# A change to a kernel

A Trainium2 kernel in Tile for eight cores. Each change is traced through the code before it is run; then its result is given, and at the end why.

## The inputs

From the reference program:

~~~python
kernel_name = 'mk_sandwich_d1_jaxref_r8_f1924f'
~~~

The reference program's inputs, by name, type and shape, before any split over the cores:

~~~text
L0_attn_x: bfloat16 [2, 1024, 128]
L0_attn_W_attn: bfloat16 [128, 384]
L0_attn_b_attn: bfloat16 [384]
L0_attn_W_proj: bfloat16 [128, 128]
L0_attn_b_proj: bfloat16 [128]
L0_ffn_Wqkv: bfloat16 [6, 128, 3072]
L0_ffn_q_scale: bfloat16 [6, 64]
L0_ffn_k_scale: bfloat16 [6, 64]
L0_ffn_Wo: bfloat16 [6, 1024, 128]
L0_ffn_ln_g: bfloat16 [6, 128]
L0_ffn_ln_b: bfloat16 [6, 128]
L0_ffn_W1: bfloat16 [6, 128, 682]
L0_ffn_b1: bfloat16 [6, 682]
L0_ffn_W2: bfloat16 [6, 341, 128]
L0_ffn_b2: bfloat16 [6, 128]
~~~

## The kernel

This version passes the check below. Lines that stand in the diff are not repeated here, as marked.

~~~python
import numpy as np
import ml_dtypes
import concourse.bass as bass
import concourse.tile as tile
from concourse import mybir
F32 = mybir.dt.float32
BF16 = mybir.dt.bfloat16
ACT = mybir.ActivationFunctionType
ALU = mybir.AluOpType
NL = 6
# ... lines 11 to 23 stand in the diff
    cols = np.arange(C0, END)
    col = cols.astype(np.float64) - 384.0
    half = np.arange(0, 64, 2, dtype=np.float64)
    inv = 1.0 / 10000.0 ** (half / 64)
    fr = col[None, :] * inv[:, None]
    base = (half + 0.4 * 64) / (1.4 * 64)
    sc = base[:, None] ** (col[None, :] / 16.0)
# ... lines 31 to 37 stand in the diff
    j = np.arange(128)[:, None]
    i = np.arange(96)[None, :]
# ... lines 40 to 54 stand in the diff
        m, m0 = ok.copy(), ok.copy()
        if first:
            m &= ~((i >= 1) & (j < 33))
            m0 &= ~(j < 32)
        per[c, :, :96] = np.where(m, 0.0, NEG)
# ... lines 60 to 434 stand in the diff
~~~

## The check

Each version is built for the chip and then run in the instruction-level simulator with its race detector on. The run must end, and the outputs must be finite and agree with the reference within bounds. A version can fail by a data race, a semaphore race, a deadlock, NaN or inf, wrong values, a read of memory that it has not written, or a refusal by the build. The simulator fills memory that was never written with NaN and refuses most reads of bytes that still belong to an earlier tile. Tile gives a tile its slot at its first write; tiles of one tag take their slots in the order in which the code first writes them, while other ready work may be reordered; a deadlock over slots is found when the kernel is built.

## Change 1, to the kernel above

~~~diff
--- before.py
+++ after.py
@@ -11,13 +11,16 @@
 END = 512
 OWN = 256
 C0 = 222
+PADE = 528
 NEG = -1.0e30
-RS = 65536.0
 QB = [(431, 512), (351, 431), (255, 351)]
 KB = [(399, 512), (319, 399), (223, 319)]
 FA = (352, 512)
 FB = (256, 352)
 EXP_SET = "natural_log_exp_and_others"
+GELU_SET = "gelu_and_others"
+NBANK = 7
+SOLVE = {'tol': 60, 'pen': (600, 100, 0), 'lat': 150, 'off': {'p2.0': 11172, 'p2.1': 6005, 'A': -643}}
 def input_shard_spec():
     return {}
 def _host_consts():
@@ -31,7 +34,7 @@
     cos, sin = np.cos(fr), np.sin(fr)
     tab = np.stack([np.tile(t, (4, 1)) for t in (cos * sc, sin * sc, cos / sc, sin / sc)], 1)
     p = np.arange(128)
-    hm = (p[:, None] // 8 == np.arange(16)[None, :]).astype(np.float64)
+    hm = ((p[:, None] // 8) % 4 == np.arange(4)[None, :]).astype(np.float64)
     ident = np.eye(128)
     cen = np.eye(128) - 1.0 / 128
     ones = np.full((128, 128), 1.0 / 128)
@@ -40,15 +43,10 @@
     d = i + 32 - j
     ok = (d >= 0) & (d <= 32)
     band = np.where(ok, 0.0, NEG)
-    z = np.zeros((128, 256))
-    z[p, 128 + 4 * (p // 32)] = 1.0
-    sel = np.zeros((128, 4, 128))
-    for h in range(16):
-        b, g = h // 4, h % 4
-        sel[h, g, 32 * b:32 * b + 32] = 1.0
+    blk = (p[:, None] // 32 == p[None, :] // 32).astype(np.float64)
     e0 = np.zeros((128, 160))
     e0[0] = 1.0
-    bfc = np.concatenate([ident, cen, ones, band, z, sel.reshape(128, 512), e0, hm, tab.reshape(128, -1)], 1)
+    bfc = np.concatenate([ident, band, hm, cen, ones, blk, e0, tab.reshape(128, -1)], 1)
     per = np.zeros((8, 128, 194))
     for c in range(8):
         first = c in (0, 4)
@@ -60,375 +58,282 @@
         per[c, :, 96:192] = np.where(m0, 0.0, NEG)
         per[c, :, 192] = 0.0 if first else 1.0
     return bfc.astype(ml_dtypes.bfloat16), per.astype(ml_dtypes.bfloat16)
+def _true_max(tc, ins, out, c_bf, c_per):
+    nc = tc.nc
+    V, A, G, PE, SP = nc.vector, nc.scalar, nc.gpsimd, nc.tensor, nc.sync
+    mm = PE.matmul
+    pools = []
+    def pool(**kw):
+        g = tc.tile_pool(**kw)
+        pools.append(g)
+        return g.__enter__()
+    cp = pool(name="sconst", bufs=1)
+    ap = pool(name="sact", bufs=2)
+    wp = pool(name="swts", bufs=1)
+    pp = pool(name="sps", bufs=1, space=bass.MemoryType.PSUM)
+    def ps(tag, shape=(128, 512), dt=F32):
+        return pp.tile(list(shape), dt, tag="s" + tag, name="s" + tag, bufs={"proj": 3, "S": 1, "T": 1, "O": 1}[tag])
+    cb = cp.tile([128, c_bf.shape[1]], BF16, name="scb")
+    SP.dma_start(out=cb[:], in_=c_bf[:, :])
+    per = cp.tile([128, 8, 194], BF16, name="sper")
+    SP.dma_start(out=per[:], in_=c_per.rearrange("e p f -> p e f"))
+    ident, band, hm, cen, ones, blk = (cb[:, a:b] for a, b in ((0, 128), (128, 224), (224, 228), (228, 356), (356, 484), (484, 612)))
+    tab = cb[:, 772:772 + 4 * 290].rearrange("p (k t) -> p k t", k=4)
+    wa = cp.tile([128, 384], BF16, name="swa")
+    SP.dma_start(out=wa[:], in_=ins["L0_attn_W_attn"][:, :])
+    wpj = cp.tile([128, 128], BF16, name="swpj")
+    SP.dma_start(out=wpj[:], in_=ins["L0_attn_W_proj"][:, :])
+    bab = cp.tile([128, 4], BF16, name="sbab")
+    SP.dma_start(out=bab[:, 0:3], in_=ins["L0_attn_b_attn"].rearrange("(k p) -> p k", p=128))
+    SP.dma_start(out=bab[:, 3:4], in_=ins["L0_attn_b_proj"].rearrange("(k p) -> p k", p=128))
+    epsb = cp.tile([128, 1], F32, name="sepsb")
+    V.memset(epsb[:], 1e-5)
+    XP = cp.tile([128, 2304], F32, name="sXP")
+    X1 = cp.tile([128, 2048], F32, name="sX1")
+    V.memset(XP[:, 0:256], 0.0)
+    bias0 = cp.tile([128, 4], F32, name="sbias0")
+    V.tensor_copy(bias0[:], bab[:])
+    pb = ps("proj")
+    mm(pb[:, 0:1], lhsT=wpj[:], rhs=bab[:, 2:3], start=True, stop=True)
+    V.tensor_tensor(out=bias0[:, 3:4], in0=pb[:, 0:1], in1=bias0[:, 3:4], op=ALU.add)
+    def ln_T(src, T):
+        xc = ps("proj")
+        mm(xc[:, :T], lhsT=cen, rhs=src, start=True, stop=True)
+        sq = ap.tile([128, 288], BF16, name="slnsq")
+        A.activation(sq[:, :T], xc[:, :T], ACT.Square)
+        var = ps("proj")
+        mm(var[:, :T], lhsT=ones, rhs=sq[:, :T], start=True, stop=True)
+        rs = ap.tile([128, 288], F32, name="slnrs")
+        A.activation(rs[:, :T], var[:, :T], ACT.Ln, bias=epsb[:])
+        A.activation(rs[:, :T], rs[:, :T], ACT.Exp, scale=-0.5)
+        return xc, rs
+    def probs(S, nq, nk, scale):
+        mx = ap.tile([128, 4], F32, name="smx")
+        V.tensor_reduce(out=mx[:nq], in_=S[:nq, :, :nk], op=ALU.max, axis=mybir.AxisListType.X)
+        V.tensor_scalar(out=mx[:nq], in0=mx[:nq], scalar1=-scale, scalar2=None, op0=ALU.mult)
+        p = ap.tile([128, 4, 128], F32, name="sp")
+        for g in range(4):
+            A.activation(p[:nq, g, :nk], S[:nq, g, :nk], ACT.Exp, scale=scale, bias=mx[:nq, g:g + 1])
+        L = ap.tile([128, 4], F32, name="sL")
+        V.tensor_reduce(out=L[:nq], in_=p[:nq, :, :nk], op=ALU.add, axis=mybir.AxisListType.X)
+        V.reciprocal(L[:nq], L[:nq])
+        pb_ = ap.tile([128, 4, 128], BF16, name="spb")
+        V.tensor_tensor(out=pb_[:nq, :, :nk], in0=p[:nq, :, :nk], in1=L[:nq, :, None].broadcast_to([nq, 4, nk]), op=ALU.mult)
+        pt = ps("T", (128, 4, 128), BF16)
+        for g in range(4):
+            PE.transpose(pt[:nk, g, :nq], pb_[:nq, g, :nk], ident[:nq, :nq])
+        pT = ap.tile([128, 4, 128], BF16, name="spT")
+        V.tensor_copy(pT[:nk, :, :nq], pt[:nk, :, :nq])
+        return pT
+    def scores(msk, nq, nk):
+        S = ps("S", (128, 4, 128))
+        for g in range(4):
+            mm(S[:nq, g, :nk], lhsT=msk[:nk, :nq], rhs=ident[:nk, :nk], start=(g == 0), stop=False)
+        return S
+    x_flat = ins["L0_attn_x"].rearrange("b t c -> (b t) c")
+    with tc.For_i(0, 8) as r:
+        pl = ap.tile([128, 194], BF16, name="spl")
+        V.tensor_copy(pl[:], per[:, bass.ds(r, 1), :].rearrange("p o f -> p (o f)"))
+        xt = ap.tile([128, 3, 128], BF16, name="sxt")
+        SP.dma_start(out=xt[:, 0:2, :], in_=x_flat[bass.ds(r * 256, 256), :].rearrange("(a p) c -> p a c", p=128))
+        SP.dma_start(out=xt[0:32, 2, :], in_=x_flat[bass.ds(((r + 7) % 8) * 256 + 224, 32), :])
+        st = ap.tile([128, 6], F32, name="sst")
+        mv = ap.tile([128, 2], F32, name="smv")
+        rs0 = ap.tile([128, 1], F32, name="srs0")
+        xn = ap.tile([128, 3, 128], BF16, name="sxn")
+        xnT = ap.tile([128, 288], BF16, name="sxnT")
+        x1 = ap.tile([128, 256], F32, name="sx1")
+        px = ps("T", (128, 2, 288), BF16)
+        for a, n in enumerate((128, 128, 32)):
+            V.bn_stats(out=st[:n], in_=xt[:n, a, :])
+            V.bn_aggr(out=mv[:n], in_=st[:n])
+            A.activation(rs0[:n], mv[:n, 1:2], ACT.Ln, bias=epsb[:n])
+            A.activation(rs0[:n], rs0[:n], ACT.Exp, scale=-0.5)
+            V.tensor_scalar(out=xn[:n, a, :], in0=xt[:n, a, :], scalar1=mv[:n, 0:1], scalar2=rs0[:n], op0=ALU.subtract, op1=ALU.mult)
+            o = (32, 160, 0)[a]
+            PE.transpose(px[:, 0, o:o + n], xn[:n, a, :], ident[:n, :n])
+            if a < 2:
+                PE.transpose(px[:, 1, o:o + n], xt[:n, a, :], ident[:n, :n])
+        V.tensor_copy(xnT[:], px[:, 0, :])
+        V.tensor_copy(x1[:], px[:, 1, 32:288])
+        qT = ap.tile([128, 288], BF16, name="sqT")
+        kT = ap.tile([128, 288], BF16, name="skT")
+        for i, dst in enumerate((qT, kT)):
+            pq = ps("proj")
+            mm(pq[:, :288], lhsT=wa[:, 128 * i:128 * i + 128], rhs=xnT[:], start=True, stop=True)
+            A.activation(dst[:], pq[:, :288], ACT.Identity, bias=bias0[:, i:i + 1])
+        aT = ap.tile([128, 256], BF16, name="saT")
+        for b0, b1 in ((0, 96), (96, 192), (192, 256)):
+            nq, nk = b1 - b0, b1 - b0 + 32
+            qm = ap.tile([128, 4, 96], BF16, name="sqm")
+            V.tensor_tensor(out=qm[:, :, :nq], in0=qT[:, None, 32 + b0:32 + b1].broadcast_to([128, 4, nq]), in1=hm[:, :, None].broadcast_to([128, 4, nq]), op=ALU.mult)
+            pv = ps("proj")
+            mm(pv[:nk, :128], lhsT=xnT[:, b0:b0 + nk], rhs=wa[:, 256:384], start=True, stop=True)
+            v0 = ap.tile([128, 128], BF16, name="sv0")
+            A.copy(v0[:nk], pv[:nk, :128])
+            O = ps("O", (128, 256))
+            for b in range(4):
+                S = scores(pl[:, 96:192] if b0 == 0 else band, nq, nk)
+                for g in range(4):
+                    mm(S[:nq, g, :nk], lhsT=qm[32 * b:32 * b + 32, g, :nq], rhs=kT[32 * b:32 * b + 32, b0:b0 + nk], start=False, stop=(g == 3))
+                pT = probs(S, nq, nk, float(1 / np.sqrt(8)))
+                for g in range(4):
+                    h = 4 * b + g
+                    mm(O[:nq, 8 * h:8 * h + 8], lhsT=pT[:nk, g, :nq], rhs=v0[:nk, 8 * h:8 * h + 8], start=True, stop=True)
+            ao = ap.tile([128, 128], BF16, name="sao")
+            V.tensor_copy(ao[:nq], O[:nq, :128])
+            pt = ps("T", (128, 128), BF16)
+            PE.transpose(pt[:, :nq], ao[:nq], ident[:nq, :nq])
+            V.tensor_copy(aT[:, b0:b1], pt[:, :nq])
+        py = ps("proj")
+        mm(py[:, :256], lhsT=wpj[:], rhs=aT[:], start=True, stop=True)
+        yb = ap.tile([128, 256], BF16, name="syb")
+        A.activation(yb[:], py[:, :256], ACT.Identity, bias=bias0[:, 3:4])
+        xc, rs = ln_T(yb[:], 256)
+        t0 = ap.tile([128, 256], F32, name="st0")
+        V.tensor_tensor(out=t0[:], in0=xc[:, :256], in1=rs[:, :256], op=ALU.mult)
+        V.tensor_tensor(out=x1[:], in0=x1[:], in1=t0[:], op=ALU.add)
+        V.tensor_copy(X1[:, bass.ds(r * 256, 256)], x1[:])
+        V.tensor_copy(yb[:], x1[:])
+        xc, rs = ln_T(yb[:], 256)
+        V.tensor_tensor(out=t0[:], in0=xc[:, :256], in1=rs[:, :256], op=ALU.mult)
+        V.tensor_copy(XP[:, bass.ds(r * 256 + 256, 256)], t0[:])
+    HC = [(0, 128), (128, 128), (256, 85)]
+    with tc.For_i(0, NL) as l:
+        W = wp.tile([128, 3072], BF16, name="sW")
+        SP.dma_start(out=W[:], in_=ins["L0_ffn_Wqkv"][bass.ds(l, 1), :, :].rearrange("o c f -> c (o f)"))
+        wo = wp.tile([128, 8, 128], BF16, name="swo")
+        SP.dma_start(out=wo[:], in_=ins["L0_ffn_Wo"].rearrange("l (k p) c -> l p k c", p=128)[bass.ds(l, 1)].rearrange("o p k c -> p (o k) c"))
+        w1 = wp.tile([128, 682], BF16, name="sw1")
+        SP.dma_start(out=w1[:], in_=ins["L0_ffn_W1"][bass.ds(l, 1), :, :].rearrange("o c f -> c (o f)"))
+        w2 = wp.tile([128, 3, 128], BF16, name="sw2")
+        b1b = wp.tile([128, 6], BF16, name="sb1b")
+        b1 = wp.tile([128, 6], F32, name="sb1")
+        V.memset(b1b[:], 0.0)
+        for k, (o, n) in enumerate(HC):
+            SP.dma_start(out=w2[0:n, k, :], in_=ins["L0_ffn_W2"][bass.ds(l, 1), o:o + n, :].rearrange("o h c -> h (o c)"))
+            for g in range(2):
+                SP.dma_start(out=b1b[0:n, 3 * g + k:3 * g + k + 1], in_=ins["L0_ffn_b1"][bass.ds(l, 1), 341 * g + o:341 * g + o + n].rearrange("o h -> h o"))
+        V.tensor_copy(b1[:], b1b[:])
+        smb = wp.tile([128, 3], BF16, name="ssmb")
+        sml = wp.tile([128, 3], F32, name="ssml")
+        for k, nm in enumerate(("L0_ffn_ln_g", "L0_ffn_ln_b", "L0_ffn_b2")):
+            SP.dma_start(out=smb[:, k:k + 1], in_=ins[nm][bass.ds(l, 1), :].rearrange("o p -> p o"))
+        V.tensor_copy(sml[:], smb[:])
+        qkb = wp.tile([128, 2, 2], BF16, name="sqkb")
+        qks = wp.tile([128, 2, 2], F32, name="sqks")
+        for k, nm in enumerate(("L0_ffn_q_scale", "L0_ffn_k_scale")):
+            for b in range(4):
+                SP.dma_start(out=qkb[32 * b:32 * b + 32, k, :], in_=ins[nm].rearrange("l (w d) -> l d w", w=2)[bass.ds(l, 1)].rearrange("o d w -> d (o w)"))
+        V.tensor_copy(qks[:], qkb[:])
+        wqk = wp.tile([128, 2, 2, 4, 128], BF16, name="swqk")
+        tabl = wp.tile([128, 2, 2, 2, 290], BF16, name="stabl")
+        for k in range(2):
+            src = W[:, 1024 * k:1024 * k + 1024].rearrange("c (b g w d) -> c w g b d", b=4, g=4, w=2)
+            for h in range(2):
+                V.tensor_copy(wqk[:, k, h].rearrange("c g (b d) -> c g b d", b=4), src[:, h])
+                V.tensor_scalar(out=tabl[:, k, 0, h, :], in0=tab[:, 2 * k, :], scalar1=qks[:, k, h:h + 1], scalar2=None, op0=ALU.mult)
+                V.tensor_scalar(out=tabl[:, k, 1, h, :], in0=tab[:, 2 * k + 1, :], scalar1=qks[:, k, 1 - h:2 - h], scalar2=(-1.0 if h == 0 else 1.0), op0=ALU.mult, op1=ALU.mult)
+        with tc.For_i(0, 8) as rr:
+            r = (rr * 7 + 7) % 8
+            pl = ap.tile([128, 194], BF16, name="spl2")
+            V.tensor_copy(pl[:], per[:, bass.ds(r, 1), :].rearrange("p o f -> p (o f)"))
+            xr = ap.tile([128, 290], F32, name="sxr")
+            V.tensor_copy(xr[:], XP[:, bass.ds(r * 256 + 222, 290)])
+            def shifted(lo):
+                xs = ap.tile([128, 290], BF16, name="sxs")
+                V.tensor_copy(xs[0:64, lo:290], xr[0:64, lo:290])
+                V.tensor_copy(xs[64:128, lo:290], xr[64:128, lo - 1:289])
+                V.tensor_scalar(out=xs[64:128, 34:35], in0=xs[64:128, 34:35], scalar1=pl[64:128, 192:193], scalar2=None, op0=ALU.mult)
+                return xs
+            xs = shifted(1)
+            qk = []
+            for i, s0 in enumerate((33, 1)):
+                T = 290 - s0
+                ab = ap.tile([128, 2, 4, 290], BF16, name="sab", bufs=1)
+                t1 = ap.tile([128, 2, 4, 290], BF16, name="st1")
+                t2 = ap.tile([128, 2, 4, 290], BF16, name="st2", bufs=1)
+                for h in range(2):
+                    for g in range(4):
+                        pq = ps("proj")
+                        mm(pq[:, :T], lhsT=wqk[:, i, h, g, :], rhs=xs[:, s0:290], start=True, stop=True)
+                        A.copy(ab[:, h, g, s0:290], pq[:, :T])
+                bc = lambda s: tabl[:, i, s, :, None, s0:290].broadcast_to([128, 2, 4, T])
+                V.tensor_tensor(out=t1[:, :, :, s0:290], in0=ab[:, :, :, s0:290], in1=bc(0), op=ALU.mult)
+                V.tensor_tensor(out=t2[:, :, :, s0:290], in0=ab[:, ::-1, :, s0:290], in1=bc(1), op=ALU.mult)
+                V.tensor_tensor(out=t1[:, :, :, s0:290], in0=t1[:, :, :, s0:290], in1=t2[:, :, :, s0:290], op=ALU.add)
+                V.tensor_tensor(out=ab[:, :, :, s0:290], in0=ab[:, :, :, s0:290], in1=ab[:, :, :, s0:290], op=ALU.mult)
+                for g in range(4):
+                    pn = ps("proj")
+                    for h in range(2):
+                        mm(pn[:, :T], lhsT=blk, rhs=ab[:, h, g, s0:290], start=(h == 0), stop=(h == 1))
+                    A.activation(pn[:, :T], pn[:, :T], ACT.Ln)
+                    rb = ap.tile([128, 290], BF16, name="srb")
+                    A.activation(rb[:, :T], pn[:, :T], ACT.Exp, scale=-0.5)
+                    V.tensor_scalar(out=rb[:, :T], in0=rb[:, :T], scalar1=1e12, scalar2=None, op0=ALU.min)
+                    V.tensor_tensor(out=t1[:, :, g, s0:290], in0=t1[:, :, g, s0:290], in1=rb[:, None, :T].broadcast_to([128, 2, T]), op=ALU.mult)
+                qk.append(t1)
+            oT = ap.tile([128, 8, 290], BF16, name="soT", bufs=1)
+            for b0, b1_ in ((33, 129), (129, 225), (225, 290)):
+                nq, nk, kb = b1_ - b0, b1_ - b0 + 32, b0 - 32
+                vt = ap.tile([128, 1024], BF16, name="svt")
+                for f in range(2):
+                    pv = ps("proj")
+                    mm(pv[:nk, :], lhsT=xs[:, kb:b1_], rhs=W[:, 2048 + 512 * f:2560 + 512 * f], start=True, stop=True)
+                    A.copy(vt[:nk, 512 * f:512 * f + 512], pv[:nk, :])
+                for b in range(4):
+                    S = scores(pl[:, 0:96] if b0 == 33 else band, nq, nk)
+                    for g in range(4):
+                        for h in range(2):
+                            mm(S[:nq, g, :nk], lhsT=qk[0][32 * b:32 * b + 32, h, g, b0:b1_], rhs=qk[1][32 * b:32 * b + 32, h, g, kb:b1_], start=False, stop=(g == 3 and h == 1))
+                    pT = probs(S, nq, nk, 8.0)
+                    O = ps("O", (128, 2, 128))
+                    for g in range(4):
+                        hd = 4 * b + g
+                        mm(O[64 * (g % 2):64 * (g % 2) + 64, g // 2, :nq], lhsT=vt[:nk, 64 * hd:64 * hd + 64], rhs=pT[:nk, g, :nq], start=True, stop=True)
+                    V.tensor_copy(oT[:, 2 * b:2 * b + 2, b0:b1_], O[:, :, :nq])
+            py = ps("proj")
+            for k in range(8):
+                mm(py[:, :257], lhsT=wo[:, k, :], rhs=oT[:, k, 33:290], start=(k == 0), stop=(k == 7))
+            V.tensor_tensor(out=xr[:, 33:290], in0=py[:, :257], in1=xr[:, 33:290], op=ALU.add)
+            xs = shifted(34)
+            xc, rs = ln_T(xs[:, 34:290], 256)
+            xn = ap.tile([128, 256], BF16, name="sxn2")
+            V.tensor_tensor(out=xn[:], in0=xc[:, :256], in1=rs[:, :256], op=ALU.mult)
+            V.tensor_scalar(out=xn[:], in0=xn[:], scalar1=sml[:, 0:1], scalar2=sml[:, 1:2], op0=ALU.mult, op1=ALU.add)
+            hb = ap.tile([128, 3, 256], BF16, name="shb")
+            for k, (o, n) in enumerate(HC):
+                pg, pa = ps("proj"), ps("proj")
+                mm(pg[:n, :256], lhsT=w1[:, 341 + o:341 + o + n], rhs=xn[:], start=True, stop=True)
+                mm(pa[:n, :256], lhsT=w1[:, o:o + n], rhs=xn[:], start=True, stop=True)
+                gl = ap.tile([128, 256], BF16, name="sgl")
+                A.activation(gl[:n], pg[:n, :256], ACT.Gelu, bias=b1[:n, 3 + k:4 + k])
+                V.scalar_tensor_tensor(out=hb[:n, k, :], in0=pa[:n, :256], scalar=b1[:n, k:k + 1], in1=gl[:n], op0=ALU.add, op1=ALU.mult)
+            py = ps("proj")
+            for k, (o, n) in enumerate(HC):
+                mm(py[:, :256], lhsT=w2[:n, k, :], rhs=hb[:n, k, :], start=(k == 0), stop=(k == 2))
+            V.scalar_tensor_tensor(out=xr[:, 34:290], in0=py[:, :256], scalar=sml[:, 2:3], in1=xr[:, 34:290], op0=ALU.add, op1=ALU.add)
+            V.tensor_copy(XP[:, bass.ds(r * 256 + 256, 256)], xr[:, 34:290])
+    of = out.rearrange("b t c -> (b t) c")
+    with tc.For_i(0, 8) as r:
+        xf = ap.tile([128, 256], BF16, name="sxf")
+        V.tensor_copy(xf[:], XP[:, bass.ds(r * 256 + 256, 256)])
+        xc, rs = ln_T(xf[:], 256)
+        t0 = ap.tile([128, 256], F32, name="sfo")
+        V.tensor_tensor(out=t0[:], in0=xc[:, :256], in1=rs[:, :256], op=ALU.mult)
+        fb = ap.tile([128, 256], BF16, name="sfb")
+        V.tensor_tensor(out=fb[:], in0=t0[:], in1=X1[:, bass.ds(r * 256, 256)], op=ALU.add)
+        pt = ps("T", (128, 2, 128), BF16)
+        for a in range(2):
+            PE.transpose(pt[:, a, :], fb[:, 128 * a:128 * a + 128], ident)
+        mo = ap.tile([128, 2, 128], BF16, name="smo")
+        V.tensor_copy(mo[:], pt[:])
+        SP.dma_start(out=of[bass.ds(r * 256, 256), :].rearrange("(a p) c -> p a c", p=128), in_=mo[:])
+    for g in reversed(pools):
+        g.__exit__(None, None, None)
 def kernel(tc: tile.TileContext, ins: dict, outs: list) -> None:
     nc = tc.nc
     bfc, per = _host_consts()
     c_bf = nc.inline_tensor(bfc, name="cbf")
     c_per = nc.inline_tensor(per, name="cper")
-    out = outs[0]
-    pools = []
-    def pool(**kw):
-        g = tc.tile_pool(**kw)
-        pools.append(g)
-        return g.__enter__()
-    cp = pool(name="const", bufs=1)
-    ap = pool(name="act", bufs=2)
-    pp = pool(name="ps", bufs=1, space=bass.MemoryType.PSUM)
-    def ps(tag, shape=(128, 512), dt=F32):
-        return pp.tile(list(shape), dt, tag=tag, name=tag, bufs={"P": 3, "S": 2, "O": 2, "T": 1}[tag])
-    mm = nc.tensor.matmul
-    V, A, G, PE = nc.vector, nc.scalar, nc.gpsimd, nc.tensor
-    A.preload_act_table_set(EXP_SET)
-    pid = nc.partition_id()
-    prev = (pid + 7) % 8
-    x_flat = ins["L0_attn_x"].rearrange("b t c -> (b t) c")
-    xt = cp.tile([96, 3, 128], BF16, name="xt")
-    nc.sync.dma_start(out=xt[:, 1:3, :], in_=x_flat[bass.ds(pid * 256 + 64, 192), :].rearrange("(a p) c -> p a c", p=96))
-    nc.sync.dma_start(out=xt[32:96, 0, :], in_=x_flat[bass.ds(pid * 256, 64), :])
-    nc.sync.dma_start(out=xt[0:32, 0, :], in_=x_flat[bass.ds(prev * 256 + 224, 32), :])
-    cb = cp.tile([128, bfc.shape[1]], BF16, name="cb")
-    nc.sync.dma_start(out=cb[:], in_=c_bf[:, :])
-    wa = cp.tile([128, 384], BF16, name="wa")
-    nc.sync.dma_start(out=wa[:], in_=ins["L0_attn_W_attn"][:, :])
-    wpj = cp.tile([128, 128], BF16, name="wpj")
-    nc.sync.dma_start(out=wpj[:], in_=ins["L0_attn_W_proj"][:, :])
-    bab = cp.tile([128, 4], BF16, name="bab")
-    nc.sync.dma_start(out=bab[:, 0:3], in_=ins["L0_attn_b_attn"].rearrange("(k p) -> p k", p=128))
-    nc.sync.dma_start(out=bab[:, 3:4], in_=ins["L0_attn_b_proj"].rearrange("(k p) -> p k", p=128))
-    perc = cp.tile([128, 194], BF16, name="perc")
-    nc.sync.dma_start(out=perc[:], in_=c_per[bass.ds(pid, 1), :, :].rearrange("o p f -> p (o f)"))
-    o = 0
-    def nxt(n):
-        nonlocal o
-        o += n
-        return cb[:, o - n:o]
-    ident, cen, ones, band, zsel, selB, e0, hm = (nxt(n) for n in (128, 128, 128, 96, 256, 512, 160, 16))
-    tab = nxt(4 * 290).rearrange("p (k t) -> p k t", k=4)
-    pmask, pmask0 = perc[:, 0:96], perc[:, 96:192]
-    vfl = perc[64:128, 192:193]
-    sml = cp.tile([128, 3, NL], BF16, name="sml")
-    for k, nm in ((0, "L0_ffn_ln_g"), (1, "L0_ffn_ln_b"), (2, "L0_ffn_b2")):
-        nc.sync.dma_start(out=sml[:, k, :], in_=ins[nm].rearrange("l p -> p l"))
-    qks = cp.tile([128, 2, 2, NL], BF16, name="qks")
-    for k, nm in ((0, "L0_ffn_q_scale"), (1, "L0_ffn_k_scale")):
-        for w in range(2):
-            for b in range(4):
-                nc.sync.dma_start(out=qks[32 * b:32 * b + 32, k, w, :], in_=ins[nm][:, 32 * w:32 * w + 32].rearrange("l d -> d l"))
-    b1t = cp.tile([128, NL, 2, 384], BF16, name="b1t")
-    G.memset(b1t[:], 0.0)
-    wqkv, wqk, wo, w1, w2 = [], [], [], [], []
-    for l in range(NL):
-        w = cp.tile([128, 3072], BF16, name=f"wqkv{l}")
-        nc.sync.dma_start(out=w[:], in_=ins["L0_ffn_Wqkv"][l, :, :])
-        wqkv.append(w)
-        w = cp.tile([128, 8, 128], BF16, name=f"wo{l}")
-        nc.sync.dma_start(out=w[:], in_=ins["L0_ffn_Wo"][l, :, :].rearrange("(k p) c -> p k c", p=128))
-        wo.append(w)
-        w = cp.tile([128, 2, 384], BF16, name=f"w1{l}")
-        G.memset(w[:, :, 341:384], 0.0)
-        nc.sync.dma_start(out=w[:, :, 0:341], in_=ins["L0_ffn_W1"][l, :, :].rearrange("c (g h) -> c g h", g=2))
-        w1.append(w)
-        w = cp.tile([128, 3, 128], BF16, name=f"w2{l}")
-        G.memset(w[64:128, 2, :], 0.0)
-        nc.sync.dma_start(out=w[:, 0:2, :], in_=ins["L0_ffn_W2"][l, 0:256, :].rearrange("(k p) c -> p k c", p=128))
-        nc.sync.dma_start(out=w[0:85, 2, :], in_=ins["L0_ffn_W2"][l, 256:341, :])
-        w2.append(w)
-        if l == 0:
-            nc.sync.dma_start(out=b1t[0:1, :, :, 0:341], in_=ins["L0_ffn_b1"].rearrange("(o l) (g h) -> o l g h", o=1, g=2))
-    epsb = cp.tile([128, 1], F32, name="epsb")
-    V.memset(epsb[:], 1e-5)
-    rsb = cp.tile([128, 1], F32, name="rsb")
-    V.memset(rsb[:], float(0.5 * np.log(RS)))
-    RC = cp.tile([128, 21, 16], F32, name="RC")
-    G.memset(RC[:], 1.0)
-    vt = [cp.tile([128, 16, 65], BF16, name=f"vt{i}") for i in range(4)]
-    for v in vt:
-        G.memset(v[:, :, 64:65], 1.0)
-    v0s = [cp.tile([128, 16, 9], BF16, name=f"v0{i}") for i in range(2)]
-    for v in v0s:
-        G.memset(v[:, :, 8:9], 1.0)
-    xr = cp.tile([128, 512], F32, name="xr")
-    x1 = cp.tile([128, 512], F32, name="x1")
-    def prep(l):
-        w = ap.tile([128, 2, 2, 4, 128], BF16, name="wqk")
-        for k in range(2):
-            src = wqkv[l][:, 1024 * k:1024 * k + 1024].rearrange("c (b g w d) -> c w g b d", b=4, g=4, w=2)
-            for h in range(2):
-                G.tensor_copy(w[:, k, h].rearrange("c g (b d) -> c g b d", b=4), src[:, h])
-        t = ap.tile([128, 2, 2, 2, 290], BF16, name="tabl")
-        for k in range(2):
-            for h in range(2):
-                V.tensor_scalar(out=t[:, k, 0, h, :], in0=tab[:, 2 * k, :], scalar1=qks[:, k, h, l:l + 1], scalar2=None, op0=ALU.mult)
-                V.tensor_scalar(out=t[:, k, 1, h, :], in0=tab[:, 2 * k + 1, :], scalar1=qks[:, k, 1 - h, l:l + 1], scalar2=(-1.0 if h == 0 else 1.0), op0=ALU.mult, op1=ALU.mult)
-        return w, t
-    def ln_T(src, T):
-        xc = ps("S")
-        mm(xc[:, :T], lhsT=cen, rhs=src, start=True, stop=True)
-        sq = ap.tile([128, 176], BF16, name="lnsq")
-        A.activation(sq[:, :T], xc[:, :T], ACT.Square)
-        var = ps("S")
-        mm(var[:, :T], lhsT=ones, rhs=sq[:, :T], start=True, stop=True)
-        rs = ap.tile([128, 176], F32, name="lnrs")
-        A.activation(rs[:, :T], var[:, :T], ACT.Ln, bias=epsb[:])
-        A.activation(rs[:, :T], rs[:, :T], ACT.Exp, scale=-0.5)
-        return xc, rs
-    st = cp.tile([96, 3, 6], F32, name="st")
-    mv = cp.tile([96, 3, 2], F32, name="mv")
-    for a in (2, 1, 0):
-        V.bn_stats(out=st[:, a, :], in_=xt[:, a, :])
-        V.bn_aggr(out=mv[:, a, :], in_=st[:, a, :])
-    r0 = cp.tile([96, 3], F32, name="r0")
-    A.activation(r0[:], mv[:, :, 1], ACT.Ln, bias=epsb[0:96])
-    A.activation(r0[:], r0[:], ACT.Exp, scale=-0.5)
-    xn = cp.tile([96, 3, 128], BF16, name="xn")
-    for a in (2, 1, 0):
-        V.tensor_scalar(out=xn[:, a, :], in0=xt[:, a, :], scalar1=mv[:, a, 0:1], scalar2=r0[:, a:a + 1], op0=ALU.subtract, op1=ALU.mult)
-    xnT = cp.tile([128, 512], BF16, name="xnT")
-    pt = ps("T", (128, 3, 96), BF16)
-    for a in range(3):
-        PE.transpose(pt[:, a, :], xn[:, a, :], ident[0:96, 0:96])
-    A.copy(xnT[:, 224:512], pt[:].rearrange("p a t -> p (a t)"))
-    pt2 = ps("T", (128, 3, 96), BF16)
-    for a in range(3):
-        PE.transpose(pt2[:, a, :], xt[:, a, :], ident[0:96, 0:96])
-    V.tensor_copy(x1[:, 224:512], pt2[:].rearrange("p a t -> p (a t)"))
-    bias0 = cp.tile([128, 4], F32, name="bias0")
-    V.tensor_copy(bias0[:], bab[:])
-    pb = ps("P", (128, 1))
-    mm(pb[:], lhsT=wpj[:], rhs=bab[:, 2:3], start=True, stop=True)
-    V.tensor_tensor(out=bias0[:, 3:4], in0=pb[:], in1=bias0[:, 3:4], op=ALU.add)
-    qT = cp.tile([128, 512], BF16, name="qT")
-    kT = cp.tile([128, 512], BF16, name="kT")
-    for i, (dst, lo) in enumerate(((qT, 256), (kT, 224))):
-        t = ps("P")
-        mm(t[:, lo:END], lhsT=wa[:, 128 * i:128 * i + 128], rhs=xnT[:, lo:END], start=True, stop=True)
-        A.activation(dst[:, lo:END], t[:, lo:END], ACT.Identity, bias=bias0[:, i:i + 1])
-    aT = cp.tile([128, 512], BF16, name="aT")
-    def first_attn(c):
-        b0, b1 = QB[c]
-        b0 = max(b0, OWN)
-        kb = b0 - 32
-        nq, nk = b1 - b0, b1 - kb
-        qm = ap.tile([128, 16, 96], BF16, name="qm", bufs=1)
-        V.tensor_tensor(out=qm[:, :, :nq], in0=qT[:, None, b0:b1].broadcast_to([128, 16, nq]), in1=hm[:, :, None].broadcast_to([128, 16, nq]), op=ALU.mult)
-        vp = ps("P", (128, 128))
-        mm(vp[:nk, :], lhsT=xnT[:, kb:b1], rhs=wa[:, 256:384], start=True, stop=True)
-        v0 = v0s[c % 2]
-        V.tensor_copy(v0[:nk, :, 0:8], vp[:nk, :].rearrange("p (h d) -> p h d", h=16))
-        pe = ap.tile([128, 16, 96], BF16, name="pe0", bufs=1)
-        msk = pmask0 if c == 2 else band
-        for g in range(4):
-            s = ps("S", (128, 4, 96))
-            mm(s[:nk, :, :nq], lhsT=ident[:nk, :nk], rhs=msk[:nk, None, :nq].broadcast_to([nk, 4, nq]), start=True, stop=False)
-            mm(s[:nk, :, :nq], lhsT=kT[:, kb:b1], rhs=qm[:, 4 * g:4 * g + 4, :nq], start=False, stop=True)
-            A.activation(pe[:nk, 4 * g:4 * g + 4, :nq], s[:nk, :, :nq], ACT.Exp, scale=float(1 / np.sqrt(8)))
-        o = ps("O", (128, 16, 9))
-        for h in range(16):
-            mm(o[:nq, h, :], lhsT=pe[:nk, h, :nq], rhs=v0[:nk, h, :], start=True, stop=True)
-        rc = RC[:nq, c, :, None]
-        V.reciprocal(rc, o[:nq, :, 8:9])
-        ao = ap.tile([128, 16, 8], BF16, name="ao")
-        V.tensor_tensor(out=ao[:nq], in0=o[:nq, :, 0:8], in1=rc.broadcast_to([nq, 16, 8]), op=ALU.mult)
-        ot = ps("T", (128, 96), BF16)
-        PE.transpose(ot[:, :nq], ao[:nq].rearrange("p h d -> p (h d)"), ident[:nq, :nq])
-        V.tensor_copy(aT[:, b0:b1], ot[:, :nq])
-    def first_tail(lo, hi):
-        T = hi - lo
-        yp = ps("S")
-        mm(yp[:, :T], lhsT=wpj[:], rhs=aT[:, lo:hi], start=True, stop=True)
-        yb = ap.tile([128, 161], BF16, name="yb")
-        A.activation(yb[:, :T], yp[:, :T], ACT.Identity, bias=bias0[:, 3:4])
-        xc, rs = ln_T(yb[:, :T], T)
-        t0 = ap.tile([128, 161], F32, name="t0")
-        V.tensor_tensor(out=t0[:, :T], in0=xc[:, :T], in1=rs[:, :T], op=ALU.mult)
-        V.tensor_tensor(out=x1[:, lo:hi], in0=x1[:, lo:hi], in1=t0[:, :T], op=ALU.add)
-        x1b = ap.tile([128, 161], BF16, name="x1b")
-        V.tensor_copy(x1b[:, :T], x1[:, lo:hi])
-        xc, rs = ln_T(x1b[:, :T], T)
-        V.tensor_tensor(out=xr[:, lo:hi], in0=xc[:, :T], in1=rs[:, :T], op=ALU.mult)
-    def shift_into(xs, lo, hi, ulo, uhi):
-        V.tensor_copy(xs[0:64, lo:hi], xr[0:64, lo:hi])
-        A.copy(xs[64:128, ulo:uhi], xr[64:128, ulo - 1:uhi - 1])
-    def flag(xs):
-        V.tensor_scalar(out=xs[64:128, OWN:OWN + 1], in0=xs[64:128, OWN:OWN + 1], scalar1=vfl, scalar2=None, op0=ALU.mult)
-    recvs = [cp.tile([128, 8, 34], BF16, name=f"recv{i}") for i in range(NL)]
-    every = [cp.tile([n, 8, 256], BF16, name=f"every{i}") for i, n in enumerate((80, 48))]
-    def attn(l, c, xs, W, kh, vtile):
-        wq, tb = W
-        (b0, b1), (k0, k1) = QB[c], KB[c]
-        kb = b0 - 32
-        nq, nk, Tk = b1 - b0, b1 - kb, k1 - k0
-        for hf in range(2):
-            vp = ps("P")
-            mm(vp[:nk, :], lhsT=xs[:, kb:b1], rhs=wqkv[l][:, 2048 + 512 * hf:2560 + 512 * hf], start=True, stop=True)
-            dst, src = vtile[:nk, 8 * hf:8 * hf + 8, 0:64], vp[:nk, :].rearrange("p (h d) -> p h d", h=8)
-            if hf:
-                V.tensor_copy(dst, src)
-            else:
-                A.copy(dst, src)
-        qh = ap.tile([128, 2, 4, 96], BF16, name="qh")
-        rf = ap.tile([128, 209], F32, name="rf")
-        r = ap.tile([128, 209], BF16, name="r")
-        for i, (s0, s1) in ((1, (k0, k1)), (0, (b0, b1))):
-            T = s1 - s0
-            ab = ap.tile([128, 2, 4, 113], BF16, name=f"ab{i}")
-            for h in range(2):
-                pr = ps("P", (128, 4, T))
-                for g in range(4):
-                    mm(pr[:, g, :], lhsT=wq[:, i, h, g, :], rhs=xs[:, s0:s1], start=True, stop=True)
-                A.copy(ab[:, h, :, :T], pr[:])
-            sq = ap.tile([128, 2, 4, 113], BF16, name=f"sq{i}")
-            V.tensor_tensor(out=sq[:, :, :, :T], in0=ab[:, :, :, :T], in1=ab[:, :, :, :T], op=ALU.mult)
-            no = i * 96
-            n2 = ps("P")
-            for h in range(2):
-                for g in range(4):
-                    mm(n2[:, :T], lhsT=zsel[:, 128 - g:256 - g], rhs=sq[:, h, g, :T], start=(h == 0 and g == 0), stop=(h == 1 and g == 3))
-            t1 = ap.tile([128, 2, 4, 113], BF16, name=f"t1{i}")
-            t2 = ap.tile([128, 2, 4, 113], BF16, name=f"t2{i}")
-            cs = s0 - C0
-            V.tensor_tensor(out=t1[:, :, :, :T], in0=ab[:, :, :, :T], in1=tb[:, i, 0, :, None, cs:cs + T].broadcast_to([128, 2, 4, T]), op=ALU.mult)
-            V.tensor_tensor(out=t2[:, :, :, :T], in0=ab[:, ::-1, :, :T], in1=tb[:, i, 1, :, None, cs:cs + T].broadcast_to([128, 2, 4, T]), op=ALU.mult)
-            G.tensor_tensor(out=t1[:, :, :, :T], in0=t1[:, :, :, :T], in1=t2[:, :, :, :T], op=ALU.add)
-            V.tensor_scalar(out=rf[:, no:no + T], in0=n2[:, :T], scalar1=1e-24, scalar2=None, op0=ALU.max)
-            A.activation(rf[:, no:no + T], rf[:, no:no + T], ACT.Ln, scale=RS)
-            A.activation(r[:, no:no + T], rf[:, no:no + T], ACT.Exp, scale=-0.5, bias=rsb[:])
-            rb = ps("P", (128, 4, T))
-            for g in range(4):
-                mm(rb[:, g, :], lhsT=selB[:, 128 * g:128 * g + 128], rhs=r[:, no:no + T], start=True, stop=True)
-            rbs = ap.tile([128, 4, 113], BF16, name=f"rbs{i}")
-            A.copy(rbs[:, :, :T], rb[:])
-            dst = kh[:, :, :, s0 - C0:s0 - C0 + T] if i else qh[:, :, :, :T]
-            V.tensor_tensor(out=dst, in0=t1[:, :, :, :T], in1=rbs[:, None, :, :T].broadcast_to([128, 2, 4, T]), op=ALU.mult)
-        msk = pmask if c == 2 else band
-        ot = ps("T", (128, 8, 96), BF16)
-        for bp in range(2):
-            sb = [ps("S", (128, 4, nq)) for _ in range(2)]
-            for s in sb:
-                mm(s[:nk], lhsT=ident[:nk, :nk], rhs=msk[:nk, None, :nq].broadcast_to([nk, 4, nq]), start=True, stop=False)
-            for g in range(4):
-                for h in range(2):
-                    for y in range(2):
-                        rws = slice(64 * bp + 32 * y, 64 * bp + 32 * y + 32)
-                        mm(sb[y][:nk, g, :], lhsT=kh[rws, h, g, kb - C0:b1 - C0], rhs=qh[rws, h, g, :nq], start=False, stop=(g == 3 and h == 1))
-            for y in range(2):
-                b = 2 * bp + y
-                pe = ap.tile([128, 4, 96], BF16, name="pe", bufs=4)
-                A.activation(pe[:nk, :, :nq], sb[y][:nk], ACT.Exp, scale=8.0)
-                o = ps("O", (128, 4, 65))
-                for g in range(4):
-                    mm(o[:nq, g, :], lhsT=pe[:nk, g, :nq], rhs=vtile[:nk, 4 * b + g, :], start=True, stop=True)
-                rc = RC[:nq, 3 + 3 * l + c, 4 * b:4 * b + 4, None]
-                V.reciprocal(rc, o[:nq, :, 64:65])
-                on = ap.tile([128, 4, 64], BF16, name="on", bufs=3)
-                V.tensor_tensor(out=on[:nq], in0=o[:nq, :, 0:64], in1=rc.broadcast_to([nq, 4, 64]), op=ALU.mult)
-                for x in range(2):
-                    PE.transpose(ot[:, 2 * b + x, :nq], on[:nq, 2 * x:2 * x + 2].rearrange("p h d -> p (h d)"), ident[:nq, :nq])
-        oT = ap.tile([128, 8, 96], BF16, name="oT")
-        A.copy(oT[:, :, :nq], ot[:, :, :nq])
-        yp = ps("S")
-        for k in range(8):
-            mm(yp[:, :nq], lhsT=wo[l][:, k, :], rhs=oT[:, k, :nq], start=(k == 0), stop=(k == 7))
-        V.tensor_tensor(out=xr[:, b0:b1], in0=yp[:, :nq], in1=xr[:, b0:b1], op=ALU.add)
-    def ffn(l, lo, hi):
-        T = hi - lo
-        xs = ap.tile([128, 512], BF16, name="xsf")
-        shift_into(xs, lo, hi, lo, hi)
-        if lo == OWN:
-            flag(xs)
-        xc, rs = ln_T(xs[:, lo:hi], T)
-        xn_ = ap.tile([128, 160], BF16, name="xnb")
-        V.tensor_tensor(out=xn_[:, :T], in0=xc[:, :T], in1=rs[:, :T], op=ALU.mult)
-        V.tensor_scalar(out=xn_[:, :T], in0=xn_[:, :T], scalar1=sml[:, 0, l:l + 1], scalar2=sml[:, 1, l:l + 1], op0=ALU.mult, op1=ALU.add)
-        hs = []
-        for g in (1, 0):
-            h = ps("S", (128, 3, T))
-            for k in range(3):
-                mm(h[:, k, :], lhsT=b1t[:, l, g, 128 * k:128 * k + 128], rhs=e0[:, :T], start=True, stop=False)
-                mm(h[:, k, :], lhsT=w1[l][:, g, 128 * k:128 * k + 128], rhs=xn_[:, :T], start=False, stop=True)
-            hs.append(h)
-        gl = ap.tile([128, 3, 160], BF16, name="gl")
-        ge = A.activation(gl[:, :, :T], hs[0][:], ACT.Gelu)
-        pre = A.preload_act_table_set(EXP_SET)
-        tc.add_manual_dep(pre.ins, ge.ins.name, mybir.DependencyInfo(mybir.DependencyClass.NoSync, mybir.DependencyReason.SCHED_ONLY), reason="table order")
-        hb = ap.tile([128, 3, 160], BF16, name="hb")
-        V.tensor_tensor(out=hb[:, :, :T], in0=hs[1][:], in1=gl[:, :, :T], op=ALU.mult)
-        yp = ps("S")
-        for k in range(3):
-            mm(yp[:, :T], lhsT=w2[l][:, k, :], rhs=hb[:, k, :T], start=(k == 0), stop=(k == 2))
-        V.scalar_tensor_tensor(out=xr[:, lo:hi], in0=yp[:, :T], scalar=sml[:, 2, l:l + 1], in1=xr[:, lo:hi], op0=ALU.add, op1=ALU.add)
-    def final(i, lo, hi):
-        T = hi - lo
-        n = T // 2
-        xb = ap.tile([128, 160], BF16, name="xb")
-        V.tensor_copy(xb[:, :T], xr[:, lo:hi])
-        xc, rs = ln_T(xb[:, :T], T)
-        fo = ap.tile([128, 160], F32, name="fo")
-        V.tensor_tensor(out=fo[:, :T], in0=xc[:, :T], in1=rs[:, :T], op=ALU.mult)
-        fb = ap.tile([128, 160], BF16, name="fb")
-        V.tensor_tensor(out=fb[:, :T], in0=fo[:, :T], in1=x1[:, lo:hi], op=ALU.add)
-        pf = ps("T", (128, 2, 128), BF16)
-        fv = fb[:, :T].rearrange("c (p a) -> c a p", a=2)
-        for a in range(2):
-            PE.transpose(pf[:n, a, :], fv[:, a, :], ident)
-        mine = cp.tile([n, 2, 128], BF16, name=f"mine{i}")
-        V.tensor_copy(mine[:], pf[:n])
-        return mine
-    with tc.collective(replica_groups=[list(range(8))], shared_outs=[t[:] for t in recvs + every], sems=NL + 2) as cc:
-        sems = cc.sems
-        def send_halo(i):
-            mh = cp.tile([128, 34], BF16, name=f"mh{i}")
-            V.tensor_copy(mh[:], xr[:, END - 34:END])
-            cc.remote_dma_broadcast_einops(recvs[i][:], mh[:], remote_sem=sems[i], repeat="R p f -> S p R f")
-            cc.wait_inc(sems[i], 16, acquire=[recvs[i][:]])
-        def take_halo(i, xs):
-            rv = recvs[i]
-            V.tensor_copy(xs[0:64, 223:256], rv[0:64, bass.ds(prev, 1), 1:34].rearrange("p o f -> p (o f)"))
-            V.tensor_copy(xs[64:128, 223:257], rv[64:128, bass.ds(prev, 1), 0:34].rearrange("p o f -> p (o f)"))
-            flag(xs)
-            V.tensor_copy(xr[:, 255:256], rv[:, bass.ds(prev, 1), 33:34].rearrange("p o f -> p (o f)"))
-        def new_xs():
-            return ap.tile([128, 512], BF16, name="xs", bufs=3)
-        W = prep(0)
-        xs = new_xs()
-        first_attn(0)
-        first_attn(1)
-        first_tail(351, 512)
-        shift_into(xs, 351, 512, 352, 512)
-        send_halo(0)
-        first_attn(2)
-        first_tail(256, 351)
-        shift_into(xs, 256, 351, 257, 352)
-        vi = 0
-        for l in range(NL):
-            kh = ap.tile([128, 2, 4, 290], BF16, name="kh")
-            attn(l, 0, xs, W, kh, vt[vi % 4])
-            attn(l, 1, xs, W, kh, vt[(vi + 1) % 4])
-            last = l + 1 == NL
-            if not last:
-                Wn = prep(l + 1)
-                xsn = new_xs()
-            ffn(l, *FA)
-            if not last:
-                shift_into(xsn, 352, 512, 353, 512)
-                send_halo(l + 1)
-            else:
-                m0 = final(0, *FA)
-                cc.remote_dma_broadcast_einops(every[0][:], m0[:].rearrange("p a c -> p (a c)"), remote_sem=sems[NL], repeat="R p f -> S p R f")
-                cc.wait_inc(sems[NL], 16, acquire=[every[0][:]])
-            take_halo(l, xs)
-            attn(l, 2, xs, W, kh, vt[(vi + 2) % 4])
-            ffn(l, *FB)
-            if not last:
-                shift_into(xsn, 256, 352, 257, 353)
-                W, xs = Wn, xsn
-            else:
-                m1 = final(1, *FB)
-                cc.remote_dma_broadcast_einops(every[1][:], m1[:].rearrange("p a c -> p (a c)"), remote_sem=sems[NL + 1], repeat="R p f -> S p R f")
-                cc.wait_inc(sems[NL + 1], 16, acquire=[every[1][:]])
-            vi += 3
-        of = out.rearrange("b t c -> (b t) c").rearrange("(r t) c -> r t c", r=8)
-        nc.sync.dma_start(out=of[:, 96:256, :].rearrange("r (p a) c -> p r (a c)", a=2), in_=every[0][:])
-        nc.sync.dma_start(out=of[:, 0:96, :].rearrange("r (p a) c -> p r (a c)", a=2), in_=every[1][:])
-    for g in reversed(pools):
-        g.__exit__(None, None, None)
+    _true_max(tc, ins, outs[0], c_bf, c_per)
~~~

### Trace

1. Hunks in order.
 - Hunk 1 drops `RS` and adds constants (`PADE`, `GELU_SET`, `NBANK`, `SOLVE`) that the printed code does not read.
 - Hunk 2 makes `hm` 4 columns wide.
 - Hunk 3 replaces `z` and `sel` by `blk` and reorders `bfc`.
 - Hunk 4 adds `_true_max`: pools `sconst`, `sact`, `swts`, `sps`; PSUM tags proj 3, S 1, T 1, O 1; buffers `XP`, `X1`; one attention loop, a layer loop with a nested loop, and an output loop.
 - The old body goes, with its collective, the `recvs`/`every` buffers, all remote DMAs and `wait_inc` calls. `kernel` now calls `_true_max` only.

2. Constant layout. ident 0-128, band 128-224, hm 224-228, cen 228-356, ones 356-484, blk 484-612, e0 612-772, tab 772-1932. The slices in `_true_max` match these offsets.

3. Removed waits. They guarded buffers that remote cores wrote. Every core now computes all 8 shards from its own inputs, so no remote write remains to be waited for.

4. Space. PSUM takes 3+1+1+1 = 6 of 8 banks. The largest tiles are 2 KiB, such as S at 4*128*4 bytes; `px` is 1152 bytes. In SBUF the large tiles include `XP` 9216, `X1` 8192, `sW` 6144, `st1` twice 4640, and `sab`, `st2`, `soT` 4640 each. The whole is roughly 116 KiB against 208 KiB usable, which closes space.

5. Could PSUM slots lock? `ln_T` holds `xc` and `var`, and the FFN holds `pg` and `pa`, each inside three slots. In the first loop O stays live over four `b` trips while S and T cycle in their own tags. In the first loop `px` is copied out before the next T tile is written. No cycle appears.

6. Are the scores accumulated correctly? `scores` issues `start=(g == 0)`. By the Trainium skill's PSUM page, that first write clears the bits of the bank in the written quadrants. The masks for g=1..3 then find clear bits and overwrite, and the later products add. All four cover the same quadrants because nq is the same. In `O[64 * (g % 2):...]` each write is a complete sum with `start=True`, so clearing a neighbour's bits loses nothing.

7. Layer order. `r = (rr * 7 + 7) % 8` gives 7 for rr=0, 6 for rr=1, 3 for rr=4, 0 for rr=7. Shard r reads `XP[r*256+222 : r*256+512]`, of which 34 columns belong to r-1. Shard r-1 is overwritten only on the following trip, so the halo holds the previous layer's values.

8. Column reads. `shifted(1)` writes 1:290 in both halves; q reads from 33 and k from 1. `shifted(34)` writes 34:290, which is what `ln_T` reads. `oT` is filled 33:129, 129:225, 225:290 and read 33:290. `px[:, 1, 0:32]` is unwritten, and the read is 32:288. `xt[0:32, 2, :]` is written and read over 32 rows. The pad rows of `w2` and `hb` stay unread through `[:n]`. No unwritten byte is read.

9. Weight and mask values. Row 64*(g%2)+d of chunk 2b+g//2 is head 4b+g, element d, as `wo` expects. The table starts at 222, so own column 34 is coordinate 256. The `per` mask for i=1 leaves j=33, which is that token itself. These agree.

10. Operand legality. `scalar_tensor_tensor` takes one PSUM input and one SBUF input. Score operands start at partitions 0, 32, 64 or 96. No GpSimd or DMA instruction touches PSUM. Nothing illegal shows.

11. The halo of shard 0. `V.memset(XP[:, 0:256], 0.0)` sets the left pad. Every write back goes to `bass.ds(r * 256 + 256, 256)`, so columns 0 to 255 stay zero through all layers. At rr=7, r=0, `xr` takes XP columns 222 to 511, and xr columns 0 to 33 are exactly 0. `xs[0:64, 1:34]` is 0, and `xs[64:128, 1:35]` copies xr columns 0 to 33, also 0. So xs columns 1 to 33 are zero on all 128 rows.

12. What does the norm do with such a column? The k projection reads columns 1:290, so its first 33 columns are 0 in `ab`, and their squares are 0. `mm(pn[:, :T], lhsT=blk, ...)` gives exactly 0 there. Next comes `A.activation(pn[:, :T], pn[:, :T], ACT.Ln)`, with neither bias nor floor. The q pass meets the same at column 33.

13. Is there a guard? The old code ran `scalar1=1e-24 ... op0=ALU.max` before Ln, with `scale=RS`, so Ln's input never fell below about 6.6e-20. The new clamp, `scalar1=1e12 ... op0=ALU.min`, stands after both activations. Ln(0) is minus infinity, stored to PSUM in `pn`. `Exp` with scale -0.5 then gives plus infinity, stored in the bf16 tile `rb`. Only then does min bring it to 1e12. The Trainium skill says that ±0 of the input is short-circuited to a per-function special result; it does not print Ln's value for zero.

14. Does the infinity spread? After the clamp, `t1 * rb` is 0*1e12 = 0, so khat is 0 there. Scores of query column 33 are 0, its softmax is uniform over 33 keys, and V is 0. `xr` column 33 remains finite, and the flag zeroes its shifted copy. The output would therefore be finite; the infinities live in `pn` and `rb`. They occur in layer 0 on the eighth inner trip and in every later layer, on every core.

15. Other Ln calls use `bias=epsb`, so a zero variance gives ln(1e-5). Softmax subtracts the row maximum, and each row keeps an allowed key, so L is at least about 1. Masked logits of -8e30 exponentiate to 0.

16. Weighing. Slots, orders, masks and layouts close. The remaining fault is the unfloored Ln on exactly zero norms, which is certain on every schedule because the pad is a memset. It stays out of the output only if infinities are tolerated on the way, and the printed lines do not settle that. A forecast of an infinity met in the first layer at shard 0 is the likelier reading; a pass by way of the late `min` is the alternative.

Verdict before the run: it produces NaN or inf (chance of passing: 40 in 100).

### Result

The version produced NaN or inf.

~~~text
concourse.bass_interp.WorkerFailure: Worker process crashed during simulation: 1 (exit code 1), 2 (exit code 1), 3 (exit code 1), 4 (exit code 1), 5 (exit code 1), 6 (exit code 1), 7 (exit code 1), 8 (exit code 1)
Worker 1 raised bass_rust.NonfiniteError: dt.float32@sproj_757_set:[[512, 128], [1, 257]]_acted has 128 nonfinite elements, 0.38910505836575876%
(The other workers' errors are in this exception's `raised`, and on stderr.)
~~~

## Trying a fix

Steps 12 and 13 found it. `sproj` with `[1, 257]` is `pn` in the q pass, T = 290 - 33; 128 of 128 * 257 elements is 0.389%, one column, the pad's. The repair must bound Ln's input, before the infinity is stored.

~~~diff
--- before.py
+++ after.py
@@ -268,8 +268,8 @@
                     for h in range(2):
                         mm(pn[:, :T], lhsT=blk, rhs=ab[:, h, g, s0:290], start=(h == 0), stop=(h == 1))
+                    V.tensor_scalar(out=pn[:, :T], in0=pn[:, :T], scalar1=1e-19, scalar2=None, op0=ALU.max)
                     A.activation(pn[:, :T], pn[:, :T], ACT.Ln)
                     rb = ap.tile([128, 290], BF16, name="srb")
                     A.activation(rb[:, :T], pn[:, :T], ACT.Exp, scale=-0.5)
-                    V.tensor_scalar(out=rb[:, :T], in0=rb[:, :T], scalar1=1e12, scalar2=None, op0=ALU.min)
                     V.tensor_tensor(out=t1[:, :, g, s0:290], in0=t1[:, :, g, s0:290], in1=rb[:, None, :T].broadcast_to([128, 2, T]), op=ALU.mult)
                 qk.append(t1)
~~~

With the floor, Ln gives about -43.7 and Exp about 3.2e9, both finite, so the late `min` has no work and goes. Zero columns still give 0. The floor lies above the old 1e-24, so it would alter squared norms under 1e-19, which real tokens hardly reach. No tile or slot is added. What remains is a value fault in the layers after this point, which no run has yet reached; the trace found none. Chance of passing: 85 in 100.

The patched version passed the check.

The run confirms that a floor before Ln removes the nonfinite value and that the check finds no second fault behind it; the patched version was not run on a chip. It cures the fault. Ln, on `A`, now also has to wait for the floor, which `V` writes into `pn` first. It gives up the change's own limit: squared norms from 1e-24 to 1e-19 are now floored as well, and no test targeted that range. Dropping the `min` was not tested alone. The other printed Ln calls have `bias=epsb`.

## Why change 1 failed

The deciding rule is the checker's, read from its message: a nonfinite result of an activation fails the run, whatever a later line does to it. Before the change, `scalar1=1e-24` with `op0=ALU.max` stood ahead of Ln, and the halo came as data from `prev`, not as an exact zero pad.

On a chip only the checker objects, not run: the Trainium skill's ScalarE page gives Exp of +Inf as +Inf, and `scalar1=1e12`, `op0=ALU.min` clips it before the multiply. This takes Ln of zero as minus infinity, which is likely.

The trace in hindsight. The forecast was right, by the real cause. Steps 11 to 13 decided it: the zero pad, the exactly zero norm, and a clamp that comes only after both activations.

The result settles the doubt left open in step 16: the check does not tolerate an infinity on the way, even one clipped later. The patched version differs only in the floor and the dropped clamp, and its pass shows that slots, order, masks and layouts hold in the simulator. Step 13's value of Ln at zero was an assumption; the report says only nonfinite, which agrees with it.

To carry over. When a rewrite replaces a floor before a logarithm by a clamp after the exponential, and pads with exact zeros, trace one padded column through every intermediate. This check rejects an infinity even where a later line clips it.
